# A change to a kernel

A Trainium2 kernel in Tile for eight cores. Each change is traced through the code before it is run; then its result is given, and at the end why.

## The inputs

From the reference program:

~~~python
kernel_name = 'mk_macaron_d2_jaxref_r4_27bbb6'
~~~

The reference program's inputs, by name, type and shape, before any split over the cores:

~~~text
L0_attn_x: bfloat16 [4, 1024, 256]
L0_attn_W: bfloat16 [32, 256]
L0_attn_b: bfloat16 [32]
L0_ffn_w_gate: bfloat16 [704, 256]
L0_ffn_w_up: bfloat16 [704, 256]
L0_ffn_w_down: bfloat16 [256, 704]
L1_attn_w_attn: bfloat16 [768, 256]
L1_attn_b_attn: bfloat16 [768]
L1_attn_w_proj: bfloat16 [256, 256]
L1_attn_b_proj: bfloat16 [256]
L1_ffn_gate_w: bfloat16 [256, 8]
L1_ffn_gate_b: bfloat16 [8]
L1_ffn_sw1: bfloat16 [1, 256, 512]
L1_ffn_sb1: bfloat16 [1, 512]
L1_ffn_sw2: bfloat16 [1, 256, 256]
L1_ffn_sb2: bfloat16 [1, 256]
L1_ffn_rw1: bfloat16 [8, 256, 512]
L1_ffn_rb1: bfloat16 [8, 512]
L1_ffn_rw2: bfloat16 [8, 256, 256]
L1_ffn_rb2: bfloat16 [8, 256]
~~~

## The kernel

This version passes the check below. Parts that the changes do not touch are left out, as marked.

~~~python
from contextlib import ExitStack
import numpy as np
import concourse.bass as bass
from concourse import mybir
from concourse.libnrt import (
    TRN2_NUM_CORES_PER_NODE,
    PhysicalAddress,
    get_dma_mask_from_physical,
    logical_to_physical_core_id,
)
BF = mybir.dt.bfloat16
F16 = mybir.dt.float16
F32 = mybir.dt.float32
I32 = mybir.dt.int32
AF = mybir.ActivationFunctionType
ALU = mybir.AluOpType
AX = mybir.AxisListType
NODE = TRN2_NUM_CORES_PER_NODE
GROUP = [list(range(8))]
BN = 44
WSC = 256.0
XSC = 16.0
HSC = 4.0
def input_shard_spec():
    return {
        "L0_attn_x": (("core_a", "core_b"), None, None),
        "L0_ffn_w_down": (("core_a", "core_b", "hbm"), None),
    }
def _arms():
    same = all(
        logical_to_physical_core_id(i, 0, trn_type="TRN2")
        == logical_to_physical_core_id(i, 1, trn_type="TRN2")
        for i in range(NODE)
    )
    return NODE if same else 4 * NODE
def _route(arm, rank):
    base = arm.logical - arm.logical % 8
    dst = logical_to_physical_core_id(base + rank, arm.node_id_4, trn_type="TRN2")
    pa = PhysicalAddress.from_phys(dst)
    mask = get_dma_mask_from_physical(int(arm) % NODE, dst)
    return pa, mask
def kernel(tc, ins, outs):
    nc = tc.nc
    with ExitStack() as st:
        _Kernel(tc, nc, ins, outs[0], st).run()
class _Kernel:
    def __init__(self, tc, nc, ins, out, st):
        self.rot = 0
        self.tc, self.nc, self.ins, self.out = tc, nc, ins, out
        self.keep = st.enter_context(tc.tile_pool(name="keep", bufs=1))
        self.st = st
        self.dram = st.enter_context(tc.tile_pool(name="dr", bufs=1, space=bass.MemoryType.DRAM))
    def weave(self, tasks):
        done, live = set(), [list(t) for t in tasks]
        while live:
            for t in list(live):
                if not set(t[2]) <= done:
                    continue
# ... lines 59 to 63 left out
                except StopIteration:
                    live.remove(t)
                    done.add(t[0])
    def big(self, name="big"):
        return self.psum.tile([128, 2, 512], F32, name=name, tag="big", bufs=2)
    def cv(self, name="cv"):
        return self.psum.tile([128, 2, 512], F32, name=name, tag="cv", bufs=1)
    def any3(self, name):
        self.rot = (self.rot + 1) % 3
        return self.cv(name) if self.rot == 2 else self.big(name)
    def sm(self, shape=(128, 512), dt=F32, name="sm"):
        return self.psum.tile(list(shape), dt, name=name, tag="sm", bufs=self.nsm)
    def w(self, shape, dt, tag, bufs=2):
        return self.work.tile(list(shape), dt, name=tag, tag=tag, bufs=bufs)
    def k(self, shape, dt, name):
        return self.keep.tile(list(shape), dt, name=name)
    def phase(self, name):
        s = ExitStack()
        self.nsm = 4 if name == "a" else 2
        self.psum = s.enter_context(self.tc.tile_pool(
            name="ps" + name, bufs=2, space=bass.MemoryType.PSUM, reuse_waits="tile"))
        self.kp = s.enter_context(self.tc.tile_pool(name="kp" + name, bufs=1, reuse_waits="tile"))
        self.work = s.enter_context(self.tc.tile_pool(name="wk" + name, bufs=2, reuse_waits="tile"))
        return s
    def kk(self, shape, dt, name):
        return self.kp.tile(list(shape), dt, name=name)
    def load(self):
        nc, ins = self.nc, self.ins
        warm = self.k([1, 8], F32, "warm")
        nc.vector.memset(warm[:], 0.0)
        nc.scalar.activation(warm[:], warm[:], AF.Silu)
        pid = nc.sync.partition_id()
        par = pid % 2
        x = ins["L0_attn_x"]
        self.xin = self.kk([128, 4, 256], BF, "xin")
        wg = ins["L0_ffn_w_gate"][:, :].rearrange("(b j) k -> j b k", j=16)
        wu = ins["L0_ffn_w_up"][:, :].rearrange("(b j) k -> j b k", j=16)
        self.wgu_raw = self.kk([88, 2, 256], BF, "wgu_raw")
        for m, src in enumerate((wg, wu)):
            for i in range(2):
                nc.sync.dma_start(
                    out=self.wgu_raw[i * 44:(i + 1) * 44, m, :],
                    in_=src[bass.ds(pid * 2 + i, 1), :, :].rearrange("o b k -> (o b) k"),
                )
        self.wd_raw = self.kk([128, 176], BF, "wd_raw")
        for a in range(4):
            nc.scalar.dma_start(
                out=self.wd_raw[a * 32:(a + 1) * 32, :],
                in_=ins["L0_ffn_w_down"][:, a * 176:(a + 1) * 176],
            )
        nc.sync.dma_start(
            out=self.xin[:, 0:2, :], in_=x[0, bass.ds(par * 256, 256), :].rearrange("(t p) c -> p t c", p=128)
        )
        nc.sync.dma_start(
            out=self.xin[:, 2:4, :], in_=x[0, bass.ds(768 - par * 256, 256), :].rearrange("(t p) c -> p t c", p=128)
        )
        ident = np.eye(128, dtype=np.float32)
        kk = np.arange(128)[:, None]
        qq = np.arange(128)[None, :]
        mask = ((kk <= qq) & ~((qq % 2 == 1) & (kk == qq - 1))).astype(np.float32)
        flags = np.zeros((2, 128, 4), np.float32)
        for p in range(2):
            flags[p, :, 0] = p
            flags[p, :, 1] = 1 - p
        sel = np.zeros((128, 1024), np.float32)
        for e in range(8):
            sel[e, e * 128:(e + 1) * 128] = 1
        bones = np.zeros((128, 4), np.float32)
        for h in range(4):
            bones[h * 32:h * 32 + 16, h] = 1
        tab = nc.inline_tensor(np.concatenate([ident, mask, bones], 1), name="tab_const")
        ftab = nc.inline_tensor(flags, name="flag_const")
        stab = nc.inline_tensor(sel[:8], name="sel_const")
        tabs = self.kk([128, 260], F32, "tabs")
        nc.scalar.dma_start(out=tabs[:], in_=tab[:, :])
        self.flags = self.k([128, 4], F32, "flags")
        nc.sync.dma_start(
            out=self.flags[:], in_=ftab[bass.ds(par, 1), :, :].rearrange("o p c -> (o p) c")
        )
        self.par, self.npar = self.flags[:, 0:1], self.flags[:, 1:2]
        self.idf = tabs[:, 0:128]
        self.id16 = self.k([128, 128], F16, "id16")
        self.idb = self.k([128, 128], BF, "idb")
        self.mask = self.k([128, 128], BF, "mask")
        self.bones = self.k([128, 4], F16, "bones")
        nc.vector.tensor_copy(self.id16[:], tabs[:, 0:128])
        nc.gpsimd.tensor_copy(self.idb[:], tabs[:, 0:128])
        nc.gpsimd.tensor_copy(self.mask[:], tabs[:, 128:256])
        nc.gpsimd.tensor_copy(self.bones[:], tabs[:, 256:260])
        self.ones = self.k([1, 512], BF, "ones")
        nc.vector.memset(self.ones[:], 1.0)
        self.zrow = self.k([1, 128], BF, "zrow")
        nc.vector.memset(self.zrow[:], 0.0)
        self.nhalf = self.k([128, 8], F32, "nhalf")
        nc.vector.memset(self.nhalf[:], -0.5)
        self.sel = self.k([8, 8, 128], F16, "sel")
        nc.gpsimd.dma_start(out=self.sel[:].rearrange("p a b -> p (a b)"), in_=stab[:, :])
        self.cw_raw = self.kk([32, 256], BF, "cw_raw")
        nc.scalar.dma_start(out=self.cw_raw[:], in_=ins["L0_attn_W"][:, :])
        self.cb = self.k([1, 32], BF, "cb")
        nc.scalar.dma_start(out=self.cb[:], in_=ins["L0_attn_b"][:].unsqueeze(0))
        self.gw = self.k([128, 2, 8], BF, "gw")
# ... lines 166 to 176 left out
        ba = ins["L1_attn_b_attn"]
        nc.sync.dma_start(
            out=self.bpad[:, :, :, 0:16],
            in_=ba[0:512].rearrange("(o g h d) -> o g h d", o=1, g=8, h=4),
        )
        self.bv = self.k([128, 2], BF, "bv")
        nc.sync.dma_start(out=self.bv[:], in_=ba[512:768].rearrange("(c p) -> p c", p=128))
        self.bp = self.k([1, 256], BF, "bp")
        nc.sync.dma_start(out=self.bp[:], in_=ins["L1_attn_b_proj"][:].unsqueeze(0))
        zero = self.kk([128, 324], F16, "zero")
        nc.vector.memset(zero[:], 0.0)
        self.band = []
        for t in range(2):
            b = self.dram.tile([2, 20736], F16, name=f"band{t}")
            nc.scalar.dma_start(out=b[:].rearrange("a (p n) -> (a p) n", n=324), in_=zero[:])
            self.band.append(b)
        self.res = self.k([128, 4, 256], F32, "res")
    def load_late(self):
        nc, ins = self.nc, self.ins
        gate = self.wdn[0:1, 0, 0:1]
        self.w1 = self.k([128, 9, 2, 512], BF, "w1")
# ... lines 198 to 210 left out
        nc.sync.dma_start(out=self.wp_raw[:], in_=ins["L1_attn_w_proj"][:, :].rearrange("(n p) c -> p n c", p=128))
    def ln_stats(self, srcs):
        nc = self.nc
        n = len(srcs)
        mv = self.w([128, n, 2], F32, f"lnmv{n}", 3)
        for i, s in enumerate(srcs):
            st = self.w([128, 6], F32, "lnst", 4)
            nc.vector.bn_stats(st[:], s)
            nc.vector.bn_aggr(mv[:, i], st[:])
        ve = self.w([128, n], F32, f"lnve{n}", 3)
        rs = self.w([128, n], F32, f"lnrs{n}", 3)
        nb = self.w([128, n], F32, f"lnnb{n}", 3)
        nc.gpsimd.tensor_scalar(ve[:], mv[:, :, 1], 1e-5, None, ALU.add)
        nc.gpsimd.tensor_tensor(rs[:], ve[:], self.nhalf[:, 0:n], ALU.pow)
        nc.vector.scalar_tensor_tensor(nb[:], mv[:, :, 0], -1.0, rs[:], ALU.mult, ALU.mult)
        return [(rs[:, i:i + 1], nb[:, i:i + 1]) for i in range(n)]
    def apply(self, dst, src, sb):
        self.nc.scalar.activation(dst, src, AF.Identity, scale=sb[0], bias=sb[1])
    def exp01(self, dst, src, shape):
        nc = self.nc
        t = self.w(shape, F32, f"ex_t{shape[1]}")
        d = self.w(shape, F32, f"ex_d{shape[1]}")
        nc.scalar.activation(t[:], src, AF.Tanh, scale=0.5)
        nc.vector.tensor_scalar(d[:], t[:], -1.0, 1.0, ALU.mult, ALU.add)
        nc.vector.reciprocal(d[:], d[:])
        nc.vector.scalar_tensor_tensor(dst, t[:], 1.0, d[:], ALU.add, ALU.mult)
    def quant(self, src, p, nb, out, tag, floor=1e-12, sc=1.0, nudge=False, veng=None, oeng=None, nt=1):
        nc = self.nc
        veng, oeng = veng or nc.vector, oeng or nc.vector
        def bc(a):
            return a.unsqueeze(1).to_broadcast([p, 16, nb])
# ... lines 242 to 252 left out
        def qt(dt, tg, bufs=2):
            if n <= 256:
                t = self.w([128, 256], dt, tg + "s", bufs)[:, 0:n]
            else:
                t = self.w([128, 704], dt, tg, bufs)[:, 0:n]
            return t.rearrange("p (a b) -> p a b", b=nb)
# ... lines 259 to 271 left out
        def split(a):
            return a if nt == 1 else a.rearrange("p j (t b) -> p j t b", t=nt)
# ... lines 274 to 283 left out
        pt = self.sm((128, 2, 2, 128), F16, "wt")
# ... lines 285 to 298 left out
    def ffn_weights_down(self):
# ... lines 300 to 313 left out
        pt = self.sm((128, 6, 32), F16, "wt")
# ... lines 315 to 321 left out
        with tc.collective(replica_groups=GROUP, shared_outs=[self.wdn[:]], sems=1) as cc:
# ... lines 323 to 326 left out
            cc.wait_inc(cc.sems[0], 16, acquire=[self.wdn[:]])
    def ffn_in(self, src, res):
        nc = self.nc
        (sb,) = self.ln_stats([src])
# ... lines 331 to 335 left out
        pt = self.sm((128, 2, 128), F16, "fxt")
# ... lines 337 to 342 left out
        res.append(xt)
    def ffn_out(self, res, src, dst):
        nc = self.nc
        xt = res[0]
# ... lines 347 to 369 left out
        pt = self.sm((128, 6, 128), F16, "fht")
# ... lines 371 to 385 left out
        nc.vector.scalar_tensor_tensor(dst, po[:], 0.5 / (WSC * HSC), src, ALU.mult, ALU.add)
    def ffn(self, src, dst):
        res = []
        yield from self.ffn_in(src, res)
        yield
        yield from self.ffn_out(res, src, dst)
    def conv_setup(self):
        nc = self.nc
        pt = self.sm((128, 2, 32), BF, "cwt")
        for kc in range(2):
            nc.tensor.transpose(pt[:, kc, :], self.cw_raw[:, kc * 128:(kc + 1) * 128], self.idb[0:32, 0:32])
        self.cwT = self.k([128, 2, 32], BF, "cwT")
        nc.vector.tensor_copy(self.cwT[:], pt[:])
        self.cxn = self.kk([128, 4, 256], F16, "cxn")
        self.halo = self.kk([32, 2, 256], F16, "halo")
    def conv_ln(self, t):
        (sb,) = self.ln_stats([self.res[:, t, :]])
        self.apply(self.cxn[:, t, :], self.res[:, t, :], sb)
        yield
# ... lines 405 to 423 left out
    def conv(self, half):
        nc = self.nc
        xn = self.cxn
        ts = (2 * half, 2 * half + 1)
        pt = self.sm((128, 2, 2, 128), F16, "cxt")
# ... lines 429 to 431 left out
        xT = self.w([128, 2, 2, 128], F16, "cxT")
        nc.scalar.copy(xT[:], pt[:])
        yield
        pl = self.sm((128, 2, 32), F32, "cpl")[:]
# ... lines 436 to 439 left out
        mx = self.w([128, 2], F32, "cmx")
        nc.vector.tensor_reduce(mx[:], pl, op=ALU.max, axis=AX.X)
        lg = self.w([128, 2, 32], F32, "clg")
        nc.vector.tensor_tensor(lg[:], pl, mx[:].unsqueeze(2).to_broadcast([128, 2, 32]), ALU.subtract)
        ex = self.w([128, 2, 32], F32, "cex")
        self.exp01(ex[:].rearrange("p t k -> p (t k)"), lg[:].rearrange("p t k -> p (t k)"), [128, 64])
        yield
        sm = self.w([128, 2], F32, "csm")
        nc.vector.tensor_reduce(sm[:], ex[:], op=ALU.add, axis=AX.X)
        rc = self.w([128, 2], F32, "crc")
        nc.vector.reciprocal(rc[:], sm[:])
        wt = self.w([128, 2, 32], F16, "cw")
        nc.vector.tensor_tensor(wt[:], ex[:], rc[:].unsqueeze(2).to_broadcast([128, 2, 32]), ALU.mult)
        b = self.band[half]
        nc.sync.dma_start(out=b[:, 0:128 * 161].rearrange("t (l c) -> l t c", c=161)[:, :, 0:32], in_=wt[:])
        yield
        bd = self.w([128, 2, 160], F16, "cband")
        nc.sync.dma_start(out=bd[:], in_=b[:, 0:128 * 160].rearrange("t (l c) -> l t c", c=160))
        yield
        yield
        pt = self.sm((128, 2, 2, 128), F16, "cbt")
        bT = self.w([128, 2, 2, 128], F16, "cbT")
        for i in range(2):
            nc.tensor.transpose(pt[:, i, 0, :], bd[:, i, 0:128], self.id16[:])
            nc.tensor.transpose(pt[0:32, i, 1, :], bd[:, i, 128:160], self.id16[:])
        nc.scalar.copy(bT[:, :, 0, :], pt[:, :, 0, :])
        nc.vector.tensor_copy(bT[0:32, :, 1, :], pt[0:32, :, 1, :])
        yield
        for i, t in enumerate(ts):
            po = self.sm((128, 256), F32, "cpo")
            nxt = self.halo[:, half, :] if i else xn[0:32, t + 1, :]
            nc.tensor.matmul(po[:], bT[:, i, 0, :], xn[:, t, :], start=True, stop=False)
            nc.tensor.matmul(po[:], bT[0:32, i, 1, :], nxt, start=False, stop=True)
            nc.vector.tensor_tensor(self.res[:, t, :], po[:], self.res[:, t, :], ALU.add)
    def moe_setup(self):
        nc = self.nc
        pt = self.sm((128, 36), BF, "b1t")
        nc.tensor.transpose(pt[:], self.b1_raw[:], self.idb[0:36, 0:36])
        self.b1 = self.k([128, 36], F32, "b1")
        nc.vector.tensor_copy(self.b1[:], pt[:])
    def route(self, ts, xT, cwT):
        nc = self.nc
        n = len(ts)
        sb = self.ln_stats([self.res[:, t, :] for t in ts])
        c1 = self.cv("mt")
        pl = c1[:, 1, 0:n * 8].rearrange("p (t e) -> p t e", t=n)
        for i, t in enumerate(ts):
            xf = self.w([128, 256], F32, "mxf")
            self.apply(xf[:], self.res[:, t, :], sb[i])
            xh = self.w([128, 2, 256], F16, "mxh")
            nc.vector.tensor_copy(xh[:, 0, :], xf[:])
            nc.vector.tensor_tensor(xh[:, 1, :], xf[:], xh[:, 0, :], ALU.subtract)
            pt = self.big("mtt")[:].bitcast(F16)[:, 0, 0:512].rearrange("p (i c t) -> p i c t", i=2, c=2)
            for k in range(2):
                for kc in range(2):
                    nc.tensor.transpose(pt[:, k, kc, :], xh[:, k, kc * 128:(kc + 1) * 128], self.id16[:])
            xl = self.w([128, 2, 128], F16, "mxl")
            nc.scalar.copy(xT[:, :, i * 128:(i + 1) * 128], pt[:, 0])
            nc.vector.tensor_copy(xl[:], pt[:, 1])
            for kc in range(2):
                nc.tensor.matmul(pl[:, i], xT[:, kc, i * 128:(i + 1) * 128], self.gw[:, kc, :], start=kc == 0, stop=False)
                nc.tensor.matmul(pl[:, i], xl[:, kc, :], self.gw[:, kc, :], start=False, stop=False)
            nc.tensor.matmul(pl[:, i], self.ones[:, 0:128], self.gb[:], start=False, stop=True)
        lg = self.w([128, 4, 8], F32, "mlg")[:, 0:n]
        nc.vector.tensor_copy(lg, pl)
        top = self.w([128, 4, 8], F32, "mtop")[:, 0:n]
        for i in range(n):
            nc.vector.max(top[:, i], lg[:, i])
        ls = self.w([128, 4, 8], F32, "mls")[:, 0:n]
        nc.vector.tensor_tensor(ls, lg, top[:, :, 0:1].to_broadcast([128, n, 8]), ALU.subtract)
        ex = self.w([128, 4, 8], F32, "mex")[:, 0:n]
        self.exp01(ex.rearrange("p t e -> p (t e)"), ls.rearrange("p t e -> p (t e)"), [128, n * 8])
        sm = self.w([128, 4], F32, "msm")[:, 0:n]
        nc.vector.tensor_reduce(sm, ex, op=ALU.add, axis=AX.X)
        rc = self.w([128, 4], F32, "mrc")[:, 0:n]
        nc.vector.reciprocal(rc, sm)
        cwm = self.w([128, 4, 8], F32, "mcwm")[:, 0:n]
        nc.vector.tensor_tensor(cwm, lg, top[:, :, 1:2].to_broadcast([128, n, 8]), ALU.is_ge)
        nc.vector.tensor_tensor(ex, ex, rc.unsqueeze(2).to_broadcast([128, n, 8]), ALU.mult)
        cw = self.w([128, 4, 8], F16, "mcw")[:, 0:n]
        nc.vector.tensor_tensor(cw, cwm, ex, ALU.mult)
        pc = c1[:].bitcast(F16)[0:8, 0, 0:n * 128]
        for i in range(n):
            nc.tensor.transpose(pc[:, i * 128:(i + 1) * 128], cw[:, i], self.id16[:])
        nc.vector.tensor_copy(cwT[0:8], pc)
    def moe(self, ts, final, dst):
        nc = self.nc
        n = len(ts)
        N = n * 128
        xT = self.w([128, 2, 512], F16, "mxT", 2)[:, :, 0:N]
        cwT = self.w([9, 512], F16, "mcwT", 2)[:, 0:N]
        nc.gpsimd.memset(cwT, 1.0)
        self.route(ts, xT, cwT)
        na = (n + 1) // 2
        acc = [self.sm((128, 2, 256), F32, "macc") for _ in range(na)]
        for a in acc:
            nc.tensor.matmul(
                a[:].rearrange("p a b -> p (a b)"), self.zrow[:], self.ones[:], start=True, stop=False
            )
        for e in (8, 0, 1, 2, 3, 4, 5, 6, 7):
            h = self.w([128, 2, 512], F16, "mh", 3)
            hs = h if e == 8 else self.w([128, 2, 512], F16, "mhs", 3)
            for j in range(2):
                ps = self.any3("mab")
                for m in range(2):
                    f0 = m * 256 + j * 128
                    for kc in range(2):
                        nc.tensor.matmul(
                            ps[:, m, 0:N], self.w1[:, e, kc, f0:f0 + 128], xT[:, kc, :], start=kc == 0, stop=kc == 1
                        )
                sa = self.w([128, 512], F16, "msa", 4)[:, 0:N]
                nc.scalar.activation(sa, ps[:, 0, 0:N], AF.Silu, bias=self.b1[:, e * 4 + j:e * 4 + j + 1])
                nc.vector.scalar_tensor_tensor(
                    h[:, j, 0:N], ps[:, 1, 0:N], self.b1[:, e * 4 + 2 + j:e * 4 + 3 + j], sa, ALU.add, ALU.mult
                )
                if e < 8:
                    nc.gpsimd.tensor_tensor(hs[:, j, 0:N], h[:, j, 0:N], cbs[:, e, 0:N], ALU.mult)
            if e == 8:
                cbs = self.w([128, 8, 512], F16, "mcbs", 1)
                for g in range(4):
                    pb = self.any3("mcb")
                    for i in range(2):
                        nc.tensor.matmul(
                            pb[:, i, 0:N], self.sel[:, 2 * g + i, :], cwT[0:8, :], start=True, stop=True
                        )
                    nc.scalar.copy(cbs[:, 2 * g:2 * g + 2, 0:N], pb[:, :, 0:N])
            for i in range(n):
                for j in range(2):
                    nc.tensor.matmul(
                        acc[i // 2][:, i % 2, :], hs[:, j, i * 128:(i + 1) * 128], self.w2[:, e, j, :],
                        start=False, stop=False,
                    )
        for i in range(n):
            nc.tensor.matmul(
                acc[i // 2][:, i % 2, :], cwT[:, i * 128:(i + 1) * 128], self.b2[:], start=False, stop=i % 2 == 1,
            )
        for i, t in enumerate(ts):
            nc.vector.scalar_tensor_tensor(
                dst[:, t, :], acc[i // 2][:, i % 2, :], 0.5, self.res[:, t, :], ALU.mult, ALU.add
            )
    def attn_setup(self):
        nc = self.nc
        self.wqk = self.k([128, 2, 8, 128], BF, "wqk")
        nc.gpsimd.memset(self.wqk[:], 0.0)
        self.wv = self.k([128, 2, 256], BF, "wv")
        self.wp = self.k([128, 2, 256], BF, "wp")
        for kc in range(2):
            for i in range(3):
                pt = self.sm((128, 2, 128), BF, "wat")
                for s in range(2):
                    nc.tensor.transpose(pt[:, s, :], self.wa_raw[:, 2 * i + s, kc * 128:(kc + 1) * 128], self.idb[:])
                if i < 2:
                    for s in range(2):
# ... lines 593 to 595 left out
                        )
                else:
                    nc.vector.tensor_copy(self.wv[:, kc, :], pt[:].rearrange("p a b -> p (a b)"))
            pt = self.sm((128, 2, 128), BF, "wat")
            for s in range(2):
                nc.tensor.transpose(pt[:, s, :], self.wp_raw[:, s, kc * 128:(kc + 1) * 128], self.idb[:])
            nc.vector.tensor_copy(self.wp[:, kc, :], pt[:].rearrange("p a b -> p (a b)"))
        self.vaf = self.k([128, 2176], BF, "va")
        nc.gpsimd.memset(self.vaf[:].bitcast(I32), 0x3F803F80)
        self.va = self.vaf[:].rearrange("p (a b c) -> p a b c", a=8, b=16)
        pt = self.sm((128, 8), F32, "wab")
        for g in range(8):
            nc.tensor.matmul(
                pt[:, g:g + 1], self.bpad[:, g].rearrange("p h d -> p (h d)"), self.ones[:, 0:1], start=True, stop=True
            )
        self.bqk = self.k([128, 8], F32, "bqk")
        nc.vector.tensor_copy(self.bqk[:], pt[:])
        bvb = self.k([128, 2, 128], BF, "bvb")
        nc.vector.tensor_copy(bvb[:], self.bv[:].unsqueeze(2).to_broadcast([128, 2, 128]))
        po = self.sm((128, 256), F32, "wpb")
        nc.tensor.matmul(po[:], self.ones[:, 0:128], self.bp[:], start=True, stop=False)
        for kc in range(2):
            nc.tensor.matmul(po[:], bvb[:, kc, :], self.wp[:, kc, :], start=False, stop=kc == 1)
        self.bpb = self.k([128, 256], F32, "bpb")
        nc.vector.tensor_copy(self.bpb[:], po[:])
    def proj_qk(self, dst, g8, xT, n):
        nc = self.nc
        ps = self.any3("qk")
        for kc in range(2):
            nc.tensor.matmul(ps[:, 0, 0:n], self.wqk[:, kc, g8, :], xT[:, kc, :], start=kc == 0, stop=kc == 1)
        nc.vector.tensor_scalar(dst, ps[:, 0, 0:n], self.bqk[:, g8:g8 + 1], None, ALU.add)
    def proj_v(self, slot, xT):
        nc = self.nc
        ps = self.any3("v")
        for kc in range(2):
            nc.tensor.matmul(ps[:, 0, 0:256], xT[:, kc, :], self.wv[:, kc, :], start=kc == 0, stop=kc == 1)
        nc.vector.tensor_copy(self.va[:, slot, :, 0:16], ps[:, 0, 0:256].rearrange("p (h d) -> p h d", d=16))
    def attention(self):
        nc, tc = self.nc, self.tc
        xT = self.kk([128, 2, 512], F16, "axT")
        sb = self.ln_stats([self.res[:, t, :] for t in range(4)])
        for t in range(4):
            xn = self.w([128, 256], F16, "axn")
            self.apply(xn[:], self.res[:, t, :], sb[t])
            pt = self.sm((128, 2, 128), F16, "axt")
            for kc in range(2):
                nc.tensor.transpose(pt[:, kc, :], xn[:, kc * 128:(kc + 1) * 128], self.id16[:])
            nc.scalar.copy(xT[:, :, t * 128:(t + 1) * 128], pt[:])
        peer = self.kk([128, 2, 512], F16, "apeer")
        with tc.collective(replica_groups=GROUP, shared_outs=[peer[:]], sems=1, stream="pair") as cc:
            for arm in tc.SwitchCoreId([mybir.EngineType.Pool], n=_arms()):
                pa, m = _route(arm, (arm.logical % 8) ^ 1)
                cc.remote_dma(
                    peer[:].rearrange("p a b -> p (a b)"), xT[:].rearrange("p a b -> p (a b)"),
                    remote_sem=cc.sems[0], pid=pa.pnc, routing_id=pa.rid, dma_engine_mask=m,
                )
                cc.wait_inc(cc.sems[0], bin(m).count("1"), acquire=[peer[:]])
        q = self.kk([128, 4, 512], F16, "aq")
        kx = self.kk([128, 4, 1024], F16, "ak")
        for g in range(4):
            self.proj_qk(q[:, g, :], g, xT[:], 512)
            self.proj_qk(kx[:, g, 0:512], 4 + g, xT[:], 512)
        for t in range(4):
            self.proj_v(t, xT[:, :, t * 128:(t + 1) * 128])
        pk = self.kk([128, 2, 512], F16, "apk")
        tmp = self.w([128, 2, 256], F16, "atmp", 1)
        nc.vector.tensor_copy(pk[:, :, 0:256], peer[:, :, 0:256])
        nc.vector.tensor_scalar(tmp[:], peer[:, :, 0:256], self.par, None, ALU.mult)
        nc.vector.scalar_tensor_tensor(pk[:, :, 256:512], peer[:, :, 256:512], self.npar, tmp[:], ALU.mult, ALU.add)
        for g in range(4):
            self.proj_qk(kx[:, g, 512:1024], 4 + g, pk[:], 512)
        for t in range(4):
            self.proj_v(4 + t, pk[:, :, t * 128:(t + 1) * 128])
        qx = self.kk([128, 4, 256], F16, "aqx")
        tm2 = self.w([128, 4, 256], F16, "atm2", 1)
        nc.vector.tensor_scalar(tm2[:], q[:, :, 0:256], self.par, None, ALU.mult)
        nc.vector.scalar_tensor_tensor(qx[:], q[:, :, 256:512], self.npar, tm2[:], ALU.mult, ALU.add)
        y = self.kk([128, 4, 4, 4, 16], F16, "ay")
        for t in range(4):
            nc.gpsimd.tensor_tensor(self.res[:, t, :], self.res[:, t, :], self.bpb[:], ALU.add)
        slots = (
            (q, 0, 0, 0, True),
            (q, 256, 256, 2, True),
            (q, 256, 0, 2, False),
            (q, 256, 512, 2, False),
            (qx, 0, 768, 4, False),
        )
        yps = {}
        def open_group(g):
            yp = self.sm((128, 6, 4, 17), F32, "yp")
            nc.tensor.matmul(
                yp[:].rearrange("p t h d -> p (t h d)"), self.zrow[:], self.ones[:, 0:408], start=True, stop=False
            )
            yps[g] = yp
        def score(g, which):
            yp = yps[g]
            for si in which:
                qt, q0, k0, yt, diag = slots[si]
                for hp in range(2):
                    ps = self.any3("s")
                    for i in range(2):
                        r = (hp * 2 + i) * 32
                        nc.tensor.matmul(
                            ps[:, i, 0:256], kx[r:r + 32, g, k0:k0 + 128], qt[r:r + 32, g, q0:q0 + 256],
                            start=True, stop=True,
                        )
                        if diag:
                            nc.tensor.matmul(
                                ps[:, i, 256:384], kx[r:r + 32, g, k0 + 128:k0 + 256],
                                qt[r:r + 32, g, q0 + 128:q0 + 256], start=True, stop=True,
                            )
                        else:
                            nc.tensor.matmul(
                                ps[:, i, 256:512], kx[r:r + 32, g, k0 + 128:k0 + 256],
                                qt[r:r + 32, g, q0:q0 + 256], start=True, stop=True,
                            )
                    n = 384 if diag else 512
                    p = self.w([128, 2, 512], BF, "ap", 4)
                    nc.scalar.activation(p[:, :, 0:n], ps[:, :, 0:n], AF.Exp, scale=0.25)
                    if diag:
                        pm = p[:].rearrange("p h (b q) -> p h b q", q=128)[:, :, 0:3:2, :]
                        mb = self.mask[:].unsqueeze(1).to_broadcast([128, 2, 128])
                        for i in range(2):
                            nc.vector.tensor_tensor(pm[:, i], pm[:, i], mb, ALU.mult)
                    for i in range(2):
                        h = hp * 2 + i
                        parts = ((0, 0, 0), (0, 1, 128), (1, 1, 256)) if diag else (
                            (0, 0, 0), (0, 1, 128), (1, 0, 256), (1, 1, 384))
                        for kt, qi, c in parts:
                            fin = si == 4 and h == 3 and kt == 1 and qi == 1
                            nc.tensor.matmul(
                                yp[:, yt + qi, h, :], p[:, i, c:c + 128], self.va[:, k0 // 128 + kt, g * 4 + h, :],
                                start=False, stop=fin,
                            )
        def close(g):
            yp = yps[g]
            yc = self.w([128, 4, 4, 17], F32, "yc")
            yx = self.w([128, 2, 4, 17], F32, "yx")
            nc.vector.tensor_copy(yx[:], yp[:, 4:6])
            nc.vector.scalar_tensor_tensor(yc[:, 0:2], yx[:], self.par, yp[:, 0:2], ALU.mult, ALU.add)
            nc.vector.scalar_tensor_tensor(yc[:, 2:4], yx[:], self.npar, yp[:, 2:4], ALU.mult, ALU.add)
            rc = self.w([128, 4, 4], F32, "yrc")
            nc.vector.reciprocal(rc[:], yc[:, :, :, 16])
            nc.vector.tensor_tensor(
                y[:, :, g], yc[:, :, :, 0:16], rc[:].unsqueeze(3).to_broadcast([128, 4, 4, 16]), ALU.mult
            )
        open_group(0)
        score(0, (0, 1, 2))
        open_group(1)
        score(1, (0, 1, 2))
        score(0, (3, 4))
        close(0)
        score(1, (3, 4))
        close(1)
        for g in (2, 3):
            open_group(g)
            score(g, (0, 1, 2, 3, 4))
            close(g)
        for t in range(4):
            pt = self.sm((128, 2, 128), F16, "yt")
            yf = y[:, t].rearrange("p g h d -> p (g h d)")
            for kc in range(2):
                nc.tensor.transpose(pt[:, kc, :], yf[:, kc * 128:(kc + 1) * 128], self.id16[:])
            yT = self.w([128, 2, 128], F16, "yT")
            nc.vector.tensor_copy(yT[:], pt[:])
            po = self.sm((128, 256), F32, "ypo")
            for kc in range(2):
                nc.tensor.matmul(po[:], yT[:, kc, :], self.wp[:, kc, :], start=kc == 0, stop=kc == 1)
            nc.vector.tensor_tensor(self.res[:, t, :], po[:], self.res[:, t, :], ALU.add)
    def run(self):
        nc, tc = self.nc, self.tc
        ph = self.phase("a")
        self.load()
        x, r = self.xin, self.res
        xa = [[] for _ in range(4)]
        self.weave([("w", self.ffn_weights(), (), 0), ("d", self.ffn_weights_down(), (), 1)]
                   + [(f"x{t}", self.ffn_in(x[:, t, :], xa[t]), (), 2 + i) for i, t in enumerate((0, 2, 1, 3))])
        self.load_late()
        self.conv_setup()
        def late():
            yield
            self.moe_setup()
            self.attn_setup()
        tasks = []
        for i, t in enumerate((0, 2, 1, 3)):
            tasks.append((f"f{t}", self.ffn_out(xa[t], x[:, t, :], r[:, t, :]), (), i))
        for t in (0, 2, 1, 3):
            tasks.append((f"l{t}", self.conv_ln(t), (f"f{t}",), 0))
        tasks.append(("swap", self.halo_swap(), ("l0", "l2"), 0))
        tasks.append(("c0", self.conv(0), ("l0", "l1", "swap"), 0))
        tasks.append(("c1", self.conv(1), ("l2", "l3", "swap"), 0))
        for t in range(4):
            tasks.append((f"g{t}", self.ffn(r[:, t, :], r[:, t, :]), (f"c{t // 2}",), t % 2))
        tasks.append(("late", late(), ("c1",), 6))
        self.weave(tasks)
        ph.close()
        ph = self.phase("b")
        self.moe((0, 1, 2, 3), False, r)
        self.attention()
        self.ob = self.kk([128, 4, 256], BF, "ob")
        gat = self.kk([128, 8, 4, 256], BF, "gat")
        nc.gpsimd.memset(gat[:].rearrange("p a b c -> p (a b c)").bitcast(F32), 0.0)
        self.moe((0, 1, 2, 3), True, self.ob)
        with tc.collective(replica_groups=GROUP, shared_outs=[gat[:]], sems=1, stream="fin") as cc:
            for arm in tc.SwitchCoreId([mybir.EngineType.Pool], n=_arms()):
                rank = arm.logical % 8
                pa, m = _route(arm, 0)
                cc.remote_dma(
                    gat[:, rank].rearrange("p a b -> p (a b)"), self.ob[:].rearrange("p a b -> p (a b)"),
                    remote_sem=cc.sems[0], pid=pa.pnc, routing_id=pa.rid, dma_engine_mask=m,
                )
                if rank == 0:
                    tot = 0
                    base = arm.logical - arm.logical % 8
                    me = int(arm) % NODE
                    for r in range(8):
                        src = logical_to_physical_core_id(base + r, arm.node_id_4, trn_type="TRN2")
                        tot += bin(get_dma_mask_from_physical(src, me)).count("1")
                    cc.wait_inc(cc.sems[0], tot, acquire=[gat[:]])
        for r in range(8):
            b, par = r // 2, r % 2
            for half, start in ((0, par * 256), (1, 768 - par * 256)):
                eng = nc.sync if half == 0 else nc.scalar
                eng.dma_start(
                    out=self.out[b, start:start + 256, :].rearrange("(t p) c -> p t c", p=128),
                    in_=gat[:, r, half * 2:half * 2 + 2, :],
                )
        ph.close()
~~~

## The check

Each version is built for the chip and then run in the instruction-level simulator with its race detector on. The run must end, and the outputs must be finite and agree with the reference within bounds. A version can fail by a data race, a semaphore race, a deadlock, NaN or inf, wrong values, a read of memory that it has not written, or a refusal by the build. The simulator fills memory that was never written with NaN and refuses most reads of bytes that still belong to an earlier tile. Tile gives a tile its slot at its first write; tiles of one tag take their slots in the order in which the code first writes them, while other ready work may be reordered; a deadlock over slots is found when the kernel is built. The race detector takes semaphore waits and drains, with what follows from them, as order. Queue order serves between TensorE's matmuls and transposes, except in the row-tile case below; on another engine it does not order a compute instruction's write after an earlier compute instruction's read, whatever the distance. It also counts as data races, when nothing orders them, two engines on one PSUM bank and 32-partition quadrant, reads included; two matmuls from different row tiles of one tiling mode into one bank and quadrant; and two Pool instructions in which different Q7 cores both read or both write the same 16 partitions, the cores being counted from each operand's start partition. A wait on an engine's compute instruction covers its earlier compute instructions. Most reads of SBUF or PSUM bytes last written under another tensor's name are refused, padding included.

## Change 1, to the kernel above

~~~diff
--- before.py
+++ after.py
@@ -46,6 +46,7 @@
 class _Kernel:
     def __init__(self, tc, nc, ins, out, st):
         self.rot = 0
+        self.flip = False
         self.tc, self.nc, self.ins, self.out = tc, nc, ins, out
         self.keep = st.enter_context(tc.tile_pool(name="keep", bufs=1))
         self.st = st
@@ -94,6 +95,7 @@
         nc.scalar.activation(warm[:], warm[:], AF.Silu)
         pid = nc.sync.partition_id()
         par = pid % 2
+        self.parreg = par
         x = ins["L0_attn_x"]
         self.xin = self.kk([128, 4, 256], BF, "xin")
         wg = ins["L0_ffn_w_gate"][:, :].rearrange("(b j) k -> j b k", j=16)
@@ -145,15 +147,16 @@
         self.id16 = self.k([128, 128], F16, "id16")
         self.idb = self.k([128, 128], BF, "idb")
         self.mask = self.k([128, 128], BF, "mask")
-        self.bones = self.k([128, 4], F16, "bones")
+        self.bones = self.k([128, 4], BF, "bones")
         nc.vector.tensor_copy(self.id16[:], tabs[:, 0:128])
         nc.gpsimd.tensor_copy(self.idb[:], tabs[:, 0:128])
         nc.gpsimd.tensor_copy(self.mask[:], tabs[:, 128:256])
         nc.gpsimd.tensor_copy(self.bones[:], tabs[:, 256:260])
         self.ones = self.k([1, 512], BF, "ones")
         nc.vector.memset(self.ones[:], 1.0)
-        self.zrow = self.k([1, 128], BF, "zrow")
-        nc.vector.memset(self.zrow[:], 0.0)
+        self.zmat = self.k([128, 128], BF, "zmat")
+        nc.vector.memset(self.zmat[:], 0.0)
+        self.zrow = self.zmat[0:1, :]
         self.nhalf = self.k([128, 8], F32, "nhalf")
         nc.vector.memset(self.nhalf[:], -0.5)
         self.sel = self.k([8, 8, 128], F16, "sel")
@@ -477,15 +480,15 @@
         nc.tensor.transpose(pt[:], self.b1_raw[:], self.idb[0:36, 0:36])
         self.b1 = self.k([128, 36], F32, "b1")
         nc.vector.tensor_copy(self.b1[:], pt[:])
-    def route(self, ts, xT, cwT):
+    def route_x(self, ts, xT, acc):
         nc = self.nc
         n = len(ts)
-        sb = self.ln_stats([self.res[:, t, :] for t in ts])
-        c1 = self.cv("mt")
-        pl = c1[:, 1, 0:n * 8].rearrange("p (t e) -> p t e", t=n)
+        pl = self.cv("mt")[:, 1, 0:n * 8].rearrange("p (t e) -> p t e", t=n)
+        lg = self.w([128, 4, 8], F32, "mlg")[:, 0:n]
         for i, t in enumerate(ts):
+            (sb,) = self.ln_stats([self.res[:, t, :]])
             xf = self.w([128, 256], F32, "mxf")
-            self.apply(xf[:], self.res[:, t, :], sb[i])
+            self.apply(xf[:], self.res[:, t, :], sb)
             xh = self.w([128, 2, 256], F16, "mxh")
             nc.vector.tensor_copy(xh[:, 0, :], xf[:])
             nc.vector.tensor_tensor(xh[:, 1, :], xf[:], xh[:, 0, :], ALU.subtract)
@@ -493,15 +496,21 @@
             for k in range(2):
                 for kc in range(2):
                     nc.tensor.transpose(pt[:, k, kc, :], xh[:, k, kc * 128:(kc + 1) * 128], self.id16[:])
-            xl = self.w([128, 2, 128], F16, "mxl")
+            xl = self.w([128, 2, 128], F16, "mxl", 4)
             nc.scalar.copy(xT[:, :, i * 128:(i + 1) * 128], pt[:, 0])
             nc.vector.tensor_copy(xl[:], pt[:, 1])
+            for _ in range(3):
+                nc.tensor.matmul(
+                    acc[0][:].rearrange("p a b -> p (a b)"), self.zmat[:], self.w1[:, 8, 0, :], start=False, stop=False
+                )
             for kc in range(2):
                 nc.tensor.matmul(pl[:, i], xT[:, kc, i * 128:(i + 1) * 128], self.gw[:, kc, :], start=kc == 0, stop=False)
                 nc.tensor.matmul(pl[:, i], xl[:, kc, :], self.gw[:, kc, :], start=False, stop=False)
             nc.tensor.matmul(pl[:, i], self.ones[:, 0:128], self.gb[:], start=False, stop=True)
-        lg = self.w([128, 4, 8], F32, "mlg")[:, 0:n]
         nc.vector.tensor_copy(lg, pl)
+        return lg
+    def route_w(self, lg, n):
+        nc = self.nc
         top = self.w([128, 4, 8], F32, "mtop")[:, 0:n]
         for i in range(n):
             nc.vector.max(top[:, i], lg[:, i])
@@ -518,10 +527,7 @@
         nc.vector.tensor_tensor(ex, ex, rc.unsqueeze(2).to_broadcast([128, n, 8]), ALU.mult)
         cw = self.w([128, 4, 8], F16, "mcw")[:, 0:n]
         nc.vector.tensor_tensor(cw, cwm, ex, ALU.mult)
-        pc = c1[:].bitcast(F16)[0:8, 0, 0:n * 128]
-        for i in range(n):
-            nc.tensor.transpose(pc[:, i * 128:(i + 1) * 128], cw[:, i], self.id16[:])
-        nc.vector.tensor_copy(cwT[0:8], pc)
+        return cw
     def moe(self, ts, final, dst):
         nc = self.nc
         n = len(ts)
@@ -529,13 +535,14 @@
         xT = self.w([128, 2, 512], F16, "mxT", 2)[:, :, 0:N]
         cwT = self.w([9, 512], F16, "mcwT", 2)[:, 0:N]
         nc.gpsimd.memset(cwT, 1.0)
-        self.route(ts, xT, cwT)
         na = (n + 1) // 2
         acc = [self.sm((128, 2, 256), F32, "macc") for _ in range(na)]
         for a in acc:
             nc.tensor.matmul(
-                a[:].rearrange("p a b -> p (a b)"), self.zrow[:], self.ones[:], start=True, stop=False
-            )
+                a[:].rearrange("p a b -> p (a b)"), self.zrow, self.ones[:], start=True, stop=False
+            )
+        lg = self.route_x(ts, xT, acc)
+        cw = self.route_w(lg, n)
         for e in (8, 0, 1, 2, 3, 4, 5, 6, 7):
             h = self.w([128, 2, 512], F16, "mh", 3)
             hs = h if e == 8 else self.w([128, 2, 512], F16, "mhs", 3)
@@ -556,6 +563,10 @@
                     nc.gpsimd.tensor_tensor(hs[:, j, 0:N], h[:, j, 0:N], cbs[:, e, 0:N], ALU.mult)
             if e == 8:
                 cbs = self.w([128, 8, 512], F16, "mcbs", 1)
+                pc = self.any3("mct")[:].bitcast(F16)[0:8, 0, 0:n * 128]
+                for i in range(n):
+                    nc.tensor.transpose(pc[:, i * 128:(i + 1) * 128], cw[:, i], self.id16[:])
+                nc.vector.tensor_copy(cwT[0:8], pc)
                 for g in range(4):
                     pb = self.any3("mcb")
                     for i in range(2):
@@ -623,7 +634,11 @@
         ps = self.any3("qk")
         for kc in range(2):
             nc.tensor.matmul(ps[:, 0, 0:n], self.wqk[:, kc, g8, :], xT[:, kc, :], start=kc == 0, stop=kc == 1)
-        nc.vector.tensor_scalar(dst, ps[:, 0, 0:n], self.bqk[:, g8:g8 + 1], None, ALU.add)
+        self.flip = not self.flip
+        if self.flip:
+            nc.vector.tensor_scalar(dst, ps[:, 0, 0:n], self.bqk[:, g8:g8 + 1], None, ALU.add)
+        else:
+            nc.scalar.activation(dst, ps[:, 0, 0:n], AF.Identity, bias=self.bqk[:, g8:g8 + 1])
     def proj_v(self, slot, xT):
         nc = self.nc
         ps = self.any3("v")
@@ -652,24 +667,24 @@
                 cc.wait_inc(cc.sems[0], bin(m).count("1"), acquire=[peer[:]])
         q = self.kk([128, 4, 512], F16, "aq")
         kx = self.kk([128, 4, 1024], F16, "ak")
-        for g in range(4):
+        qx = self.kk([128, 4, 256], F16, "aqx")
+        pk = self.kk([128, 2, 512], F16, "apk")
+        sq = self.kk([128, 12, 512], BF, "asq")
+        def own(g):
             self.proj_qk(q[:, g, :], g, xT[:], 512)
             self.proj_qk(kx[:, g, 0:512], 4 + g, xT[:], 512)
-        for t in range(4):
-            self.proj_v(t, xT[:, :, t * 128:(t + 1) * 128])
-        pk = self.kk([128, 2, 512], F16, "apk")
-        tmp = self.w([128, 2, 256], F16, "atmp", 1)
-        nc.vector.tensor_copy(pk[:, :, 0:256], peer[:, :, 0:256])
-        nc.vector.tensor_scalar(tmp[:], peer[:, :, 0:256], self.par, None, ALU.mult)
-        nc.vector.scalar_tensor_tensor(pk[:, :, 256:512], peer[:, :, 256:512], self.npar, tmp[:], ALU.mult, ALU.add)
-        for g in range(4):
+        def other(g):
             self.proj_qk(kx[:, g, 512:1024], 4 + g, pk[:], 512)
-        for t in range(4):
-            self.proj_v(4 + t, pk[:, :, t * 128:(t + 1) * 128])
-        qx = self.kk([128, 4, 256], F16, "aqx")
-        tm2 = self.w([128, 4, 256], F16, "atm2", 1)
-        nc.vector.tensor_scalar(tm2[:], q[:, :, 0:256], self.par, None, ALU.mult)
-        nc.vector.scalar_tensor_tensor(qx[:], q[:, :, 256:512], self.npar, tm2[:], ALU.mult, ALU.add)
+            tm2 = self.w([128, 256], F16, "atm2", 2)
+            nc.vector.tensor_scalar(tm2[:], q[:, g, 0:256], self.par, None, ALU.mult)
+            nc.vector.scalar_tensor_tensor(qx[:, g, :], q[:, g, 256:512], self.npar, tm2[:], ALU.mult, ALU.add)
+        def blend():
+            tmp = self.w([128, 2, 256], F16, "atmp", 1)
+            nc.vector.tensor_copy(pk[:, :, 0:256], peer[:, :, 0:256])
+            nc.vector.tensor_scalar(tmp[:], peer[:, :, 0:256], self.par, None, ALU.mult)
+            nc.vector.scalar_tensor_tensor(
+                pk[:, :, 256:512], peer[:, :, 256:512], self.npar, tmp[:], ALU.mult, ALU.add
+            )
         y = self.kk([128, 4, 4, 4, 16], F16, "ay")
         for t in range(4):
             nc.gpsimd.tensor_tensor(self.res[:, t, :], self.res[:, t, :], self.bpb[:], ALU.add)
@@ -684,7 +699,7 @@
         def open_group(g):
             yp = self.sm((128, 6, 4, 17), F32, "yp")
             nc.tensor.matmul(
-                yp[:].rearrange("p t h d -> p (t h d)"), self.zrow[:], self.ones[:, 0:408], start=True, stop=False
+                yp[:].rearrange("p t h d -> p (t h d)"), self.zrow, self.ones[:, 0:408], start=True, stop=False
             )
             yps[g] = yp
         def score(g, which):
@@ -739,18 +754,33 @@
             nc.vector.tensor_tensor(
                 y[:, :, g], yc[:, :, :, 0:16], rc[:].unsqueeze(3).to_broadcast([128, 4, 4, 16]), ALU.mult
             )
+        own(0)
+        for t in range(4):
+            self.proj_v(t, xT[:, :, t * 128:(t + 1) * 128])
         open_group(0)
         score(0, (0, 1, 2))
+        own(1)
         open_group(1)
         score(1, (0, 1, 2))
+        blend()
+        other(0)
+        for t in range(4):
+            self.proj_v(4 + t, pk[:, :, t * 128:(t + 1) * 128])
         score(0, (3, 4))
         close(0)
+        other(1)
+        own(2)
+        other(2)
         score(1, (3, 4))
         close(1)
-        for g in (2, 3):
-            open_group(g)
-            score(g, (0, 1, 2, 3, 4))
-            close(g)
+        own(3)
+        other(3)
+        open_group(2)
+        score(2, (0, 1, 2, 3, 4))
+        close(2)
+        open_group(3)
+        score(3, (0, 1, 2, 3, 4))
+        close(3)
         for t in range(4):
             pt = self.sm((128, 2, 128), F16, "yt")
             yf = y[:, t].rearrange("p g h d -> p (g h d)")
@@ -762,6 +792,71 @@
             for kc in range(2):
                 nc.tensor.matmul(po[:], yT[:, kc, :], self.wp[:, kc, :], start=kc == 0, stop=kc == 1)
             nc.vector.tensor_tensor(self.res[:, t, :], po[:], self.res[:, t, :], ALU.add)
+    def guard(self, sq):
+        nc = self.nc
+        gp = self.any3("gd")
+        gm = gp[:, 0, 0:192].rearrange("p (i t h) -> p i t h", i=12, t=4)
+        for i in range(12):
+            for t in range(4):
+                nc.tensor.matmul(gm[:, i, t], sq[:, i, t * 128:(t + 1) * 128], self.bones[:], start=True, stop=True)
+        mx = self.w([128, 2], F32, "gmx", 1)
+        nc.vector.tensor_reduce(mx[:, 0:1], gp[:, 0, 0:64], op=ALU.max, axis=AX.X)
+        nc.vector.tensor_reduce(mx[:, 1:2], gp[:, 0, 64:192], op=ALU.max, axis=AX.X)
+        for i in range(2):
+            nc.tensor.transpose(gp[0:1, 1, i * 128:(i + 1) * 128], mx[:, i:i + 1], self.idf)
+        m1 = self.w([1, 2], F32, "gm1", 1)
+        nc.vector.tensor_reduce(
+            m1[:], gp[0:1, 1, 0:256].rearrange("p (i t) -> p i t", i=2), op=ALU.max, axis=AX.X
+        )
+        pr = self.w([1, 1], F32, "gpr", 1)
+        nc.vector.tensor_tensor(pr[:], m1[:, 0:1], m1[:, 1:2], ALU.mult)
+        bad = self.w([1, 1], I32, "gbad", 1)
+        nc.vector.tensor_scalar(bad[:], pr[:], (4.0 * 75.0) ** 2, None, ALU.is_ge)
+        return bad
+    def safe_attention(self, q, kx, y):
+        nc = self.nc
+        low = np.arange(256)
+        causal = (low[None, :] <= low[:, None]) & ~((low[:, None] % 2 == 1) & (low[None, :] == low[:, None] - 1))
+        vis = np.zeros((2, 512, 1024), bool)
+        for p in range(2):
+            vis[p, 0:256, 0:256] = causal
+            vis[p, 256:512, 256:512] = causal
+            vis[p, 256:512, 0:256] = True
+            vis[p, 256:512, 512:768] = True
+            vis[p, (256 if p == 0 else 0):(512 if p == 0 else 256), 768:1024] = True
+        table = nc.inline_tensor(np.where(vis, 0, -1e30).astype(np.float32), name="vis_const")
+        for t in range(4):
+            mk = self.w([128, 1024], F32, "zmask", 1)
+            nc.sync.dma_start(
+                out=mk[:],
+                in_=table[bass.ds(self.parreg, 1), t * 128:(t + 1) * 128, :].rearrange("o p c -> (o p) c"),
+            )
+            for h in range(16):
+                g, r = h // 4, (h % 4) * 32
+                ps = self.big("zs")
+                for i in range(2):
+                    nc.tensor.matmul(
+                        ps[:, i, :], q[r:r + 32, g, t * 128:(t + 1) * 128], kx[r:r + 32, g, i * 512:(i + 1) * 512],
+                        start=True, stop=True,
+                    )
+                sc = self.w([128, 1024], F32, "zsc", 1)
+                nc.vector.tensor_tensor(sc[:], ps[:].rearrange("p a b -> p (a b)"), mk[:], ALU.add)
+                mx = self.w([128, 1], F32, "zmx", 2)
+                nc.vector.tensor_reduce(mx[:], sc[:], op=ALU.max, axis=AX.X)
+                nc.vector.tensor_scalar(mx[:], mx[:], -0.25, None, ALU.mult)
+                p = self.w([128, 1024], BF, "zp", 1)
+                nc.scalar.activation(p[:], sc[:], AF.Exp, scale=0.25, bias=mx[:])
+                pt = self.sm((128, 8, 128), BF, "zpt")
+                for c in range(8):
+                    nc.tensor.transpose(pt[:, c, :], p[:, c * 128:(c + 1) * 128], self.idb[:])
+                pT = self.w([128, 8, 128], BF, "zpT", 1)
+                nc.vector.tensor_copy(pT[:], pt[:])
+                yp = self.sm((128, 17), F32, "zy")
+                for c in range(8):
+                    nc.tensor.matmul(yp[:], pT[:, c, :], self.va[:, c, h, :], start=c == 0, stop=c == 7)
+                rc = self.w([128, 1], F32, "zrc", 2)
+                nc.vector.reciprocal(rc[:], yp[:, 16:17])
+                nc.vector.tensor_scalar(y[:, t, g, h % 4, :], yp[:, 0:16], rc[:], None, ALU.mult)
     def run(self):
         nc, tc = self.nc, self.tc
         ph = self.phase("a")
~~~

### Trace

1. The diff, hunk by hunk.
 - `__init__`: adds the Python flag `self.flip`.
 - `load`: keeps `par` as `self.parreg`; `bones` becomes BF; `zrow` becomes row 0 of a new `zmat` [128,128] BF.
 - `route` splits into `route_x` (statistics per tile, `mxl` with 4 buffers, three zero matmuls into `acc[0]` per tile, returns `lg`) and `route_w` (returns `cw`).
 - `moe`: opens `acc` (tag `sm`) before routing; the `pc` transposes move to an `any3` tile under `if e == 8`.
 - `proj_qk`: alternates VectorE and ScalarE evacuation.
 - `attention`: `own`, `other` and `blend` are interleaved with `score`; `atm2` becomes [128,256]; `sq` is declared; `open_group` uses the `zrow` view.
 - `guard` and `safe_attention` are added.

2. `zmat`. Are all its bytes written before `self.zmat[:]` is used as a 128-row stationary operand? `nc.vector.memset(self.zmat[:], 0.0)` covers 128 by 128. The row view `self.zmat[0:1, :]` starts at partition 0, as `self.ones` does, so K=1 matches on both operands. It takes 256 bytes per partition, the same as the old one-row tile reserved.

3. `bones`. A GpSimd copy of fp32 `tabs[:, 256:260]` into BF holds only 0 and 1, exact in BF. Its printed reader is `guard`, where `sq` is BF as well. Nothing in the printed `run`, `attention` or `moe` calls `guard` or `safe_attention`, so their instructions are never emitted. That includes the read of `self.idf`, whose storage belongs to phase a.

4. `sq = self.kk([128, 12, 512], BF, "asq")` has no writer and no reader. Could it be read unwritten? No call passes it anywhere. Could it break space? It is at most 12 × 512 × 2 = 12288 bytes. With it counted, the large printed phase-b `kp` tiles (`gat` 16384, `ak` 8192, `aq` 4096, `asq`, and several of 2048) come to about 53 KiB. With the visible `wk` tiles and weights that is far below the 208 KiB usable.

5. `moe` PSUM slots. In phase b, `nsm` is 2, so `sm` has two one-bank slots; `big` has two slots of two banks and `cv` one of two: 2 + 4 + 2 = 8 banks. With n=4, na=2 and the two `acc` tiles now hold both `sm` slots during routing. Does routing ask for a third `sm`? `route_x` uses `self.cv("mt")` and `self.big("mtt")`; `route_w` uses no PSUM; `pc` uses `any3`. None takes `sm`, so no wait for a held slot forms.

6. The `cv` slot. Formerly `c1` held both logits and `pc`. Now `pl` lives in bank 1 of `mt`, last read by `nc.vector.tensor_copy(lg, pl)`. Suppose the next `any3` gives `rot == 2`: its first matmul waits for that copy, which depends only on earlier routing. `mct` at e=8 comes after two `mab` tiles, and those are consumed by `sa` and `h`. If `mct` lands on `cv`, it waits for an earlier consumer, never for itself. The order is acyclic.

7. Zero matmuls. For i=0, three matmuls with `start=False` add `zmat.T @ w1[:, 8, 0, :]` to `acc[0]`; over four tiles that makes 12. The operands are [128,128] and [128,512] BF; the output is 512 fp32, exactly one bank. The opening matmul with `start=True` wrote all 512 columns and all 128 partitions, so the bits are set and these add 0 times a finite weight. By the Trainium skill's PSUM page a `first_mm` clears its own bank only; `pl` groups are in another bank, so the `acc` state survives. `w1` is the tensor that the expert matmuls read in full, so Tile orders its load before this use. Only one accumulation group is live in each `acc` bank.

8. The row-tile rule for that bank: the K=1 opener and the final K=9 `cwT` matmul both start at partition 0; the new ones are K=128. No two different row tiles of one mode meet here.

9. Routing data. `(sb,) = self.ln_stats([self.res[:, t, :]])` with n=1 slices `nhalf[:, 0:1]`, and `apply` consumes it in the same trip; tags with three buffers rotate over i=0..3 behind those reads. Four `xl` buffers serve four trips. `pl[:, i]` groups run start on kc=0 through stop at the bias; an earlier i is complete before the next start clears bits, so its values remain. The copy covers all 32 columns.

10. `cwT`. The GpSimd memset sets nine rows to 1. `pc` is [8,512] F16 inside bank 0 of its tile; four transposes of `cw[:, i]` [128,8] fill 4 × 128 columns. The copy to rows 0..7 precedes the `mcb` matmuls in code, and row 8 stays 1 for `b2`. Expert 8 needs neither `cbs` nor `cwT`, since `hs = h`. Experts 0..7 come after `cbs` is filled for g=0..3, so the late move leaves no reader ahead of its writer.

11. `proj_qk` on ScalarE: Identity with bias `bqk[:, g8:g8+1]`, fp32, one value per partition, reading PSUM and writing F16 SBUF. The result is x + bias, as on VectorE. Each tile has one evacuating engine, and Tile orders it after the matmuls, so no two engines meet in a bank.

12. Attention, group 0. `own(0)` writes `q[:,0]` and `kx[:,0,0:512]`; `proj_v` writes `va` slots 0..3. `score(0,(0,1,2))` reads k0 = 0, 256, 0, hence keys below 512 and slots 0..3. `blend` fills both halves of `pk`; `peer` carries the `acquire` of the collective. `other(0)` writes `kx[:,0,512:1024]` and `qx[:,0]`; `proj_v(4+t)` writes slots 4..7. Then `score(0,(3,4))` reads k0 = 512 and 768, slots 4..7. Every byte has its writer earlier.

13. Groups 1 to 3. `own(1)` precedes `score(1,(0,1,2))`; `other(1)` precedes `score(1,(3,4))`. `own(2)` and `other(2)` precede `open_group(2)`; likewise for 3. The per-group `tm2` blend reads `q[:, g, 0:256]` and `q[:, g, 256:512]`, equal to the former whole-tensor form.

14. Do the interleaved projections need `sm` while `yp` 0 and 1 hold both slots? `proj_qk` and `proj_v` use `any3`; `yp` 2 and 3 are opened after `close(0)` and `close(1)`. The final `yt` and `ypo` follow `close(3)`. So each `sm` claim has an earlier tile that ends without it.

15. Left-out lines (parts of `load`, `conv`, `halo_swap` and others) might name `zrow` or `bones`; that cannot be settled, and the verdict does not rest on it.

16. Weighing. No printed step gives a fault. The riskiest new access is the zero matmul into `acc[0]` while the logits accumulate; it is closed by the `start=True` opener over the whole bank and by `pl` living in the `cv` bank. The residual doubt is the never-written `sq`. The forecast is a pass.

Verdict before the run: it passes the check (chance of passing: 88 in 100).

### Result

The version passed the check.

## Why change 1 passed

A near version deadlocked:

~~~text
concourse.bass_interp.DeadlockException: Deadlock detected!
Tile axt_2719 (needed by I-2720, InstMatmult from kernel.py::657) is waiting for a slot of tag 'sm' of pool 'psb' (bufs=2); all of that tag's slots are held by axt_2707, axt_2713.
If the tiles on a line above must be live at the same time, raise bufs= for their tag or give some of them another tag.
Core 0, ins I-2249, BassTilePoolBoundary (release boundary of pool kpa) from kernel.py::890 deadlocked waiting for instruction I-4408, InstMatmult from kernel.py::810 to complete in instruction I-2249
[cut]
~~~

From that version to this one:

~~~diff
--- before.py
+++ after.py
@@ -500,5 +500,5 @@
             nc.scalar.copy(xT[:, :, i * 128:(i + 1) * 128], pt[:, 0])
             nc.vector.tensor_copy(xl[:], pt[:, 1])
-            for _ in range(0):
+            for _ in range(3):
                 nc.tensor.matmul(
                     acc[0][:].rearrange("p a b -> p (a b)"), self.zmat[:], self.w1[:, 8, 0, :], start=False, stop=False
@@ -674,9 +674,6 @@
             self.proj_qk(q[:, g, :], g, xT[:], 512)
             self.proj_qk(kx[:, g, 0:512], 4 + g, xT[:], 512)
-            nc.gpsimd.tensor_tensor(sq[:, g], q[:, g, :], q[:, g, :], ALU.mult)
-            nc.gpsimd.tensor_tensor(sq[:, 4 + g], kx[:, g, 0:512], kx[:, g, 0:512], ALU.mult)
         def other(g):
             self.proj_qk(kx[:, g, 512:1024], 4 + g, pk[:], 512)
-            nc.gpsimd.tensor_tensor(sq[:, 8 + g], kx[:, g, 512:1024], kx[:, g, 512:1024], ALU.mult)
             tm2 = self.w([128, 256], F16, "atm2", 2)
             nc.vector.tensor_scalar(tm2[:], q[:, g, 0:256], self.par, None, ALU.mult)
@@ -782,5 +779,4 @@
         score(2, (0, 1, 2, 3, 4))
         close(2)
-        bad = self.guard(sq)
         open_group(3)
         score(3, (0, 1, 2, 3, 4))
~~~

The change could most easily have broken in `guard`. Its line `nc.tensor.transpose(gp[0:1, 1, i * 128:(i + 1) * 128], mx[:, i:i + 1], self.idf)` reads `tabs`, a tile of phase a's pool, since `self.idf = tabs[:, 0:128]` and `tabs = self.kk(...)`. `run` calls `ph.close()` before `self.phase("b")`, so a phase-b reader would make kpa's release wait on phase-b work.

What keeps this version right is that the printed code nowhere calls `guard`.

The near version had `bad = self.guard(sq)` after `close(2)`. Counting lines from the hunk header, with that version's four extra lines, puts the `self.idf` transpose at the place the message names for I-4408. The message says I-2249, "release boundary of pool kpa", waits for I-4408. Phase b's early work likely waits on that boundary, and I-4408 comes after it, which closes the cycle. The line about `axt_2707` and `axt_2713` is likely a consequence: their readers cannot finish, so the `sm` slots stay held.

The deciding rule comes from the code and the message: a closed pool is released only after the last access to its tiles. The near version was refused while being built, so nothing reached a chip.

The zero matmuls are safe because the `start=True` opener covers the whole `acc` bank.

The trace in hindsight. The forecast was right. Step 3 decided it: `guard` is never called, "That includes the read of `self.idf`, whose storage belongs to phase a." It did not say that a call would deadlock. Step 4's "come to about 53 KiB" recounts to 53248 bytes, which is 52 KiB; the conclusion stands. Step 16 ranks "the zero matmul into `acc[0]`" as riskiest, whereas the near version, with no such matmul (`range(0)`), failed through `guard`. The pass settles step 15's doubt about `zrow` and `bones` in left-out lines, and step 4's about the unwritten `sq`, as far as the check goes.

To carry over. When a change adds a helper that reads a tile from an earlier phase's pool, check whether the helper is called after that pool's `ph.close()`; the call, not the definition, is what ties the pool's release to later work.
